# A change to a kernel

A Trainium2 kernel in raw Bass. Each change is traced through the code before it is run; then its result is given, and at the end why.

## The inputs

From the reference program:

~~~python
kernel_name = 'mk_gnn_preln_d2_gnn_r32_5f2463'
~~~

The reference program's inputs, by name, type and shape:

~~~text
x: float32 [3125, 128]
src: int32 [103125]
dst: int32 [103125]
edge_weight: float32 [103125]
L0_gnn_W_S_w: float32 [128, 128]
L0_gnn_W_S_b: float32 [128]
L0_gnn_W_N_w: float32 [128, 128]
L0_gnn_W_N_b: float32 [128]
L1_gnn_Wq: float32 [128, 128]
L1_gnn_bq: float32 [128]
L1_gnn_Wk: float32 [128, 128]
L1_gnn_bk: float32 [128]
L1_gnn_Wv: float32 [128, 128]
L1_gnn_bv: float32 [128]
L1_gnn_Ws: float32 [128, 128]
L1_gnn_bs: float32 [128]
~~~

## The kernel

This version passes the check below. Parts that the changes do not touch are left out, as marked.

~~~python
import math
from contextlib import ExitStack
import numpy as np
import concourse.bass as bass
from concourse import mybir
ALU = mybir.AluOpType
ACT = mybir.ActivationFunctionType
AX = mybir.AxisListType.X
AXY = mybir.AxisListType.XY
F32 = mybir.dt.float32
BF16 = mybir.dt.bfloat16
I32 = mybir.dt.int32
P = 128
N = 3125
D = 128
E = 103125
NT = -(-N // P)
NP = NT * P
EPS = 1e-5
CHUNK = 256
NCH = -(-E // CHUNK)
EP = NCH * CHUNK
EC = EP // P
PAD_NODE = 1 << 20
TAIL = P
SLOTS = P
WORDS = 5
W_KEY, W_LO, W_W = 0, 1, 2
QN = 32
NQ = NP // (2 * QN)
NB = -(-NQ // 4)
NW = NB
WG = [(0, 2), (2, 3), (5, 3), (8, 3), (11, 2)]
LN_ACT = 17
LN_DVE = NT - LN_ACT
KEYS = 2 * NT
GP = 8
PW = 1024 // GP
TWO = 2
BLOCKS = 4
HOTS = BLOCKS + 1
NG = QN // GP
FIELDS = 5
F_KEY, F_LO, F_W = 0, 1, 2
assert sum(n for _, n in WG) == NW
assert EC * P == EP and NQ % 2 == 0 and 2 * KEYS <= PW
TINY = 2.0 ** -60
EULER = math.e
STEEP = 2.0 ** 60
FLOOR = 2.0 ** 60
PC = [(a, min(4, NT - a)) for a in range(0, NT, 4)]
NPC = len(PC)
TURNS = (((0, 1), (2, 3), (4, 5), (6,)), ((0, 1), (2, 3), (4, 5), (6,)))
SUMS = ((None, 0, 1, 2), (3, 4, 5, 6))
ADDS = (((4, 5), (6, None)), ((0, 1), (2, 3)))
LAST = NT // 2
TAIL_SUMS = ((LAST - 1, 3), (LAST - 1, 4), (LAST, 0), (LAST, 1), (LAST - 1, 5), (LAST, 2), (LAST - 1, 6), (LAST, 3), (LAST, 4),
             (LAST, 5), (LAST, 6))
TAIL_TURNS = {0: (0, 1), 1: (2,), 2: (3,), 4: (4,), 5: (5,), 6: (6,)}
TAIL_FROM = NPC * (LAST - 1) + 3
SLOTS0 = 2 * NG
assert NPC < SLOTS0 and NPC % 2 == 1 and NT % 2 == 1
HC = 5
NC = NT // HC
CW = HC * P
assert NC * HC == NT
SG = [(0, 6), (6, 6), (12, 6), (18, 8)]
NTP = NT + 1
NSG = len(SG)
RING = 4
LOOP_FROM, LOOPS = 3, (NT - 4) // RING
LOOP_TO = LOOP_FROM + LOOPS * RING
STEPS = NT + 3
assert sum(n for _, n in SG) == NTP and all(n % 2 == 0 for _, n in SG) and NSG % 2 == 0 and LOOP_TO < NT
TG = [(a, min(4, NT - a)) for a in range(0, NT, 4)]
FD = 640
NF = NP // FD
FH = FD // 2
def build_gnn(nc, x, dst, dst_next, dst_far, dst_rows, samples, src, edge_weight, ids, consts, slow_iota,
              ws_t, wn_t, wq, wk, wv, wskip, b_s, b_n, bq, bk, bv, b_skip, out):
    outer = ExitStack()
    with outer:
        def sem(name):
            return outer.enter_context(nc.semaphore(name))
        def sb(stack, name, shape, dt=F32):
            return stack.enter_context(nc.sbuf_tensor(name, shape, dt))
        records = nc.dram_tensor("records", (EP + TAIL, WORDS), F32).ap()
        gt = nc.dram_tensor("gt", (NT, P, NT, P), F32).ap()
        wt = nc.dram_tensor("wt", (NT, P, NT, P), F32).ap()
        bank = [outer.enter_context(nc.psum_tensor(f"bank{i}", [P, 2, 512], F32)) for i in range(4)]
        def ps(i):
            return bank[i // 2][:, i % 2, :]
# ... lines 93 to 108 left out
        WS_, WN_, WQ_, WK_, WV_, WX_ = range(6)
        kt3 = kT[:].rearrange("p (t f) -> p t f", t=NT)
        hT3 = hT[:].rearrange("p (t f) -> p t f", t=NT)
        qt3 = qT[:].rearrange("p (t f) -> p t f", t=NT)
        stage_end = sem("stage_end")
        s_samp, s_dst, s_src, s_w, s_const, s_x, s_wts = (
            sem(n) for n in ("s_samp", "s_dst", "s_src", "s_w", "s_const", "s_x", "s_wts"))
        v_step = sem("v_step")
        s_ewx = sem("s_ewx")
        s_idx = sem("s_idx")
        s_chunk = [sem(f"s_chunk{g}") for g in range(len(WG))]
        s_start = sem("s_start")
        s_win = [sem(f"s_win{g}") for g in range(len(WG))]
        s_split = sem("s_split")
        s_part = sem("s_part")
# ... lines 124 to 130 left out
        s_recst = sem("s_recst")
        s_bad = sem("s_bad")
        s_badsum = sem("s_badsum")
        s_flag = sem("s_flag")
        s_xin = sem("s_xin")
        s_xt = sem("s_xt")
        s_xtev = sem("s_xtev")
        s_init = sem("s_init")
        s_id = sem("s_id")
        s_tab = sem("s_tab")
        s_x0 = sem("s_x0")
        s_sum = sem("s_sum")
        s_std = sem("s_std")
        s_ln = sem("s_ln")
        s_xn = sem("s_xn")
        s_tp = sem("s_tp")
        s_hT = sem("s_hT")
        s_hn = sem("s_hn")
        s_hnev = sem("s_hnev")
        def end_stage(eng, k):
            eng.drain().then_inc(stage_end, 1)
            eng.wait_ge(stage_end, 5 * (k - 1))
        def start_slow(eng):
            eng.drain().then_inc(slow_start, 1)
            eng.wait_ge(slow_start, 5)
        s1 = ExitStack()
        win_stack = ExitStack()
        xt = sb(win_stack, "xt", [P, FIELDS, NB * P], BF16)
        lo_tab = sb(win_stack, "lo_tab", [P, P, TWO], BF16)
        key_tab = sb(win_stack, "key_tab", [P, KEYS, TWO], BF16)
        ctab = sb(s1, "ctab", [P, 2 * P + KEYS])
        samp_f = sb(s1, "samp_f", [P, NCH])
        junk = sb(s1, "junk", [P, 6, NCH], BF16)
        dst_i = sb(s1, "dst_i", [P, EC], I32)
        dstn_i = sb(s1, "dstn_i", [P, EC], I32)
        dstf_i = sb(s1, "dstf_i", [P, EC], I32)
        odd_i = sb(s1, "odd_i", [P, EC], I32)
        src_i = sb(s1, "src_i", [P, EC], I32)
        w_in = sb(s1, "w_in", [P, EC])
        src_lo = sb(s1, "src_lo", [P, EC], I32)
        src_hi = sb(s1, "src_hi", [P, EC], I32)
# ... lines 172 to 208 left out
        ln_c = sb(s2, "ln_c", [P, 2, 2, HC])
# ... lines 210 to 213 left out
        f_w = sb(s2f, "f_w", [P, EC])
        f_i = sb(s2f, "f_i", [P, 2, EC], I32)
        f_dnum = sb(s2f, "f_dnum", [P, FD])
        f_snum = sb(s2f, "f_snum", [P, P])
        f_oh = sb(s2f, "f_oh", [P, P])
        f_od = sb(s2f, "f_od", [P, 2, FD])
        f_g = sb(s2f, "f_g", [P, 2, FD])
        s2f.close()
        win_stack.close()
        onehot = sem("onehot")
        groups = sem("groups")
        evacs = sem("evacs")
        st = [sem("st0"), sem("st1")]
        fs_load, fs_exp, fs_cvt, fs_num, fs_oh, fs_used, fs_mm, fs_ev, fs_st, fs_free = (
            sem(n) for n in ("fs_load", "fs_exp", "fs_cvt", "fs_num", "fs_oh", "fs_used", "fs_mm", "fs_ev", "fs_st", "fs_free"))
        s34 = ExitStack()
        vals = sb(s34, "vals", [P, NT, D + 1])
        turned, l0_ev, l0_mm, l0_add = (sem(n) for n in ("turned", "l0_ev", "l0_mm", "l0_add"))
        fs_wl = [sem("fs_wl0"), sem("fs_wl1")]
        ln_step, xn_scaled, xn_ready, ln_std, ln_inv, ln_done, xn_turned, hc_ready = (
            sem(n) for n in ("ln_step", "xn_scaled", "xn_ready", "ln_std", "ln_inv", "ln_done", "xn_turned", "hc_ready"))
        k_mm, q_mm, v_mm, skip_mm, proj_a, proj_v, s_qb = (
            sem(n) for n in ("k_mm", "q_mm", "v_mm", "skip_mm", "proj_a", "proj_v", "s_qb"))
        s4 = ExitStack()
        mx = sb(s4, "mx", [P, P])
        mcol = sb(s4, "mcol", [P, 1])
        diag = sb(s4, "diag", [P, P])
        mbc = sb(s4, "mbc", [P, 2, P])
        rden = sb(s4, "rden", [P, 2, 1])
        pre = sb(s4, "pre", [P, 2, D])
        pos = sb(s4, "pos", [P, 2, D])
        neg = sb(s4, "neg", [P, 2, D])
        res = sb(s4, "res", [P, 2, D])
        sm = sb(s4, "sm", [P, RING, NTP * P])
        gl_sb = sb(s4, "gl_sb", [P, RING, NTP * P])
        s4.close()
        s34.close()
        gl = [sem(f"gl{k}") for k in range(RING)]
        seeded, primed, pad_ready = sem("seeded"), sem("primed"), sem("pad_ready")
# ... lines 253 to 259 left out
        def score_bank(g):
            return bank[g % 2][:].rearrange("p a b -> p (a b)")
        def twos(v, a, n):
            return sm[:, v % 2, a * P:(a + n) * P].rearrange("p (k d i) -> p k d i", d=P, i=2)
        def weights(v, a, n):
            return sm[:, 2 + v % 2, a * P:(a + n) * P]
        def live(t):
            return not isinstance(t, int) or 0 <= t < NT
        def window_field(b, f):
            return xin[:, b, :] if f == F_KEY else win4[:, b, :, 2 * (W_LO + f - F_LO) + 1]
        def pair(i):
            return bank[i][:].rearrange("p a b -> p (a b)")
        @block.sync
        def _(sp):
# ... lines 274 to 290 left out
            for s, n in ((groups, 2 * NG), (evacs, 4), (st[0], 16), (st[1], 16), (turned, NPC + 1), (l0_ev, 2),
                         (l0_mm, 2 * NPC), (l0_add, NPC + 2), (masked, 2), (num_ready, RING), (mbc_ready, 1), (sub_done, 2 * NSG),
                         (pre_ready, 2), (out_ready, 2), (out_st[0], 16), (out_st[1], 16),
                         (fs_used, 1), (fs_ev, 4), (fs_free, 1)):
# ... lines 295 to 302 left out
            def load_w(t, v):
                tile = sp.snap(t) if not isinstance(t, int) else t
                sp.wait_ge(turned, NPC * t + 1)
                sp.dma_start(wst[v][:],
                             wt[bass.ds(tile, 1), :, :, :].rearrange("b p h n -> (b p) (h n)")).then_inc(fs_wl[v], 16)
            with sp.If(fast):
                def store_tile(i, v):
                    tile = sp.snap(i * 2 + v)
                    sp.wait_ge(evacs, 4 + (i * 2 + v + 1) * (4 * NG))
                    sp.dma_start(gt[bass.ds(tile, 1), :, :, :].rearrange("b p h n -> (b p) (h n)"),
                                 gst[v][:].rearrange("p h n -> p (h n)")).then_inc(st[v], 16)
# ... lines 314 to 320 left out
                start_slow(sp)
                sp.dma_start(f_i[:, 0, :], dst.rearrange("(p c) -> p c", p=P)).then_inc(fs_load, 16)
                sp.dma_start(f_i[:, 1, :], src.rearrange("(p c) -> p c", p=P)).then_inc(fs_load, 16)
                sp.dma_start(f_w[:], edge_weight.rearrange("(p c) -> p c", p=P)).then_inc(fs_load, 16)
                sp.dma_start(f_dnum[:], slow_iota).then_inc(fs_load, 16)
                fq = FD // P
                with sp.Fori(0, NF) as c:
                    with sp.Fori(0, NT) as h:
                        sp.wait_ge(fs_ev, (c * NT + h) * 4 + 8)
                        for table, k in ((gt, 0), (wt, 1)):
                            sp.dma_start(
                                table[bass.ds(c * fq, fq), :, bass.ds(h, 1), :].rearrange("b p h n -> p (b h) n"),
                                f_g[:, k, :].rearrange("p (b n) -> p b n", n=P)).then_inc(fs_st, 16)
                        sp.wait_ge(fs_st, (c * NT + h) * 32 + 32)
                        sp.sem_inc(fs_free, 1)
                with sp.Fori(0, NT // 2) as i:
                    load_w(i * 2, 0)
                    load_w(i * 2 + 1, 1)
                load_w(NT - 1, 0)
            end_stage(sp, 2)
            def load_g(t, v):
                tile = t if isinstance(t, int) else sp.snap(t)
                if not isinstance(t, int) or t >= RING:
                    sp.wait_ge(masked, 2 + (t - RING + 1) * NSG)
                sp.dma_start(gl_sb[:, v, 0:NT * P], gt[bass.ds(tile, 1), :, :, :].rearrange("b p h n -> (b p) (h n)")).then_inc(gl[v], 16)
            for t in range(RING):
                load_g(t, t)
            def store_rows(t, u):
                sp.wait_ge(out_ready, 2 + t + 1)
                if isinstance(t, int):
                    rows = min(P, N - t * P)
                    sp.dma_start(out[t * P:t * P + rows, :], res[0:rows, u, :]).then_inc(out_st[u], 16)
                else:
                    sp.dma_start(out[bass.ds(sp.snap(t * P), P), :], res[:, u, :]).then_inc(out_st[u], 16)
            load_g(RING, 0)
            with sp.Fori(0, (NT - 5) // RING) as i:
                for k in range(RING):
                    load_g(i * RING + k + 5, (k + 5) % RING)
                    store_rows(i * RING + k, k % 2)
# ... lines 360 to 364 left out
        def _(pool):
# ... lines 366 to 377 left out
            pool.wait_ge(s_flag, 1)
            fast = pool.value_load(flag[0:1, 0:1], min_val=0, max_val=1)
            def neighbour_features():
                pool.wait_ge(s_wts, 16 * 12)
                for n, (a, k) in enumerate(TG):
                    pool.wait_ge(s_hnev, n + 1)
                    pool.tensor_tensor(hv[:, a:a + k, :], hv[:, a:a + k, :], brow[:, 0:1, :].to_broadcast([P, k, D]),
                                       ALU.add).then_inc(s_hvb, 1)
            with pool.If(fast):
                pool.wait_ge(s_recst, 32)
                for g, (a, n) in enumerate(WG):
                    pool.wait_ge(s_start, g + 1)
                    for k in range(a, a + n):
                        pool.indirect_dma_start(win[:, k, :], None, records,
                                                bass.IndirectOffsetOnAxis(start_i[:, k:k + 1], 0)).then_inc(s_win[g], 16)
                neighbour_features()
            with pool.Else():
                neighbour_features()
                start_slow(pool)
            def normalise_chunk(d):
                pool.wait_ge(ln_done, d + 1)
                if d >= 2:
                    pool.wait_ge(xn_turned, d - 1)
                inv, shift = (ln_c[:, d % 2, r, :].unsqueeze(2).to_broadcast([P, HC, D]) for r in range(2))
                pool.tensor_tensor(xn[:, d % 2, :, :], xs[:, d * HC:(d + 1) * HC, :], inv, ALU.mult).then_inc(xn_scaled, 1)
                pool.wait_ge(xn_scaled, d + 1)
                pool.tensor_tensor(xn[:, d % 2, :, :], xn[:, d % 2, :, :], shift, ALU.add).then_inc(xn_ready, 1)
            normalise_chunk(0)
            normalise_chunk(1)
            end_stage(pool, 2)
            pool.memset(vals[:, :, D:D + 1], 1.0).then_inc(pad_ready, 1)
            pool.memset(gl_sb[:, :, NT * P:NTP * P], -FLOOR).then_inc(pad_ready, 1)
            for d in range(2, NC):
                normalise_chunk(d)
            def subtract_max(t, v):
                pool.wait_ge(mbc_ready, 1 + t + 1)
                for a, n in SG:
                    part = twos(v, a, n)
                    top = mbc[:, v % 2, :].unsqueeze(1).unsqueeze(3).to_broadcast([P, n // 2, P, 2])
                    pool.tensor_tensor(part, part, top, ALU.subtract).then_inc(sub_done, 1)
            def elu_rows(t, u, uses):
                pool.wait_ge(pos_ready, t + 1)
                pool.wait_ge(out_st[u], 16 * uses + 16)
                pool.tensor_tensor(res[:, u, :], pos[:, u, :],
                                   xs[:, bass.ds(t, 1), :].rearrange("p t f -> p (t f)"), ALU.add).then_inc(pos_step, 1)
                pool.wait_ge(pos_step, t + 1)
                pool.wait_ge(elu_exp, 3 * t + 3)
                pool.tensor_tensor(res[:, u, :], res[:, u, :], neg[:, u, :], ALU.add).then_inc(out_ready, 1)
            def pool_step(t, v, uses):
                if live(t - 1):
                    subtract_max(t - 1, (v - 1) % RING)
                if live(t - 3):
                    elu_rows(t - 3, (v - 3) % 2, uses)
# ... lines 431 to 438 left out
        def _(act):
# ... lines 440 to 465 left out
            def normalise(n):
                a, k = TG[n]
                for t in range(a, a + k):
                    ins = nc.scalar.activation(kt3[:, t, :], xs[:, t, :], ACT.Relu, bias=nmean[:, t:t + 1],
                                               scale=mean[:, t:t + 1])
                ins.then_inc(s_xn, 1)
            def copy_turned(n):
                a, k = TG[n]
                act.wait_ge(s_tp, n + 1)
                nc.scalar.copy(hT[:, a * P:(a + k) * P], ps(n % 2)[:, 0:k * P]).then_inc(s_hT, 1)
            def act_features(from_, to):
                for n in range(from_, to):
                    if n < len(TG):
                        normalise(n)
                    if n >= 1:
                        copy_turned(n - 1)
            def act_neighbours(from_, to):
                for n in range(from_, to):
                    a, k = TG[n]
                    act.wait_ge(s_hn, n + 1)
                    nc.scalar.copy(hv[:, a:a + k, :].rearrange("p t f -> p (t f)"), ps(6 + n % 2)[:, 0:k * D]).then_inc(s_hnev, 1)
            def take_windows(from_, to):
                for b in range(WG[from_][0], sum(WG[to - 1])):
                    act.wait_ge(s_xt, b + 1)
                    nc.scalar.copy(xt[:, :, b * P:(b + 1) * P],
                                   ps(4 + b % 2).bitcast(BF16)[:, 0:FIELDS * P].rearrange("p (f n) -> p f n", f=FIELDS)
                                   ).then_inc(s_xtev, 1)
            def root(d):
                act.wait_ge(ln_step, d * 3 + 3)
                nc.scalar.activation(ln_c[:, d % 2, 0, :], mv[:, :, 1], ACT.Sqrt, bias=eps_col[:, 0:1]).then_inc(ln_std, 1)
            def act_piece(s, w, j, q, used=None):
                a, n = PC[j][0], PC[j][1] * P
                at = (w + j) % 2
                act.wait_ge(turned, NPC + 1 + NPC * s + j + 1)
                act.wait_ge(l0_mm, used or NPC * (q + 1) + j + 1)
                nc.scalar.copy(wsb[w][:, a * P:a * P + n], ps(4 + at)[:, 0:n]).then_inc(l0_ev, 1)
            act.wait_ge(s_ln, 3)
            act.wait_ge(s_wts, 16 * 12)
            with act.If(fast):
                def evacuate(t, v, uses, j):
                    u, g = j // NG, j % NG
                    if j == 0:
                        act.wait_ge(st[v], uses * 16 + 16)
                        act.wait_ge(turned, NPC * t + 1)
                    act.wait_ge(groups, 2 * NG + t * SLOTS0 + j + 1)
                    cells = pair(g % 2).rearrange("p (j c) -> p j c", c=PW)
                    node = u * 2 * QN + g * 2 * GP
                    counts = cells[:, :, 0:KEYS].rearrange("p j (s h) -> p h j s", s=2)
# ... lines 514 to 517 left out
                def act_tile(t, v, uses, p):
                    for j in range(SLOTS0):
                        evacuate(t, v, uses, j)
                        if isinstance(t, int) and t == 0 and j == 3:
                            act_neighbours(4, len(TG))
                            take_windows(1, 3)
                        if isinstance(t, int) and t == 0 and j == 7:
                            take_windows(3, 5)
                        if p is not None and j % 2 == 1:
                            for piece in TURNS[v][j // 2]:
                                act_piece(t - 1, 1 - v, piece, p)
                act_features(0, 3)
                take_windows(0, 1)
                act_features(3, len(TG) + 1)
                act_neighbours(0, 4)
                act_tile(0, 0, 0, None)
                act_tile(1, 1, 0, 0)
                act_tile(2, 0, 1, 0)
                with act.Fori(1, NT // 2) as i:
                    act_tile(i * 2 + 1, 1, i, i)
                    act_tile(i * 2 + 2, 0, i + 1, i)
                for j in range(NPC):
                    used = 2 * NPC + TAIL_FROM + TAIL_SUMS.index((LAST - 1, j)) + 1 if j >= 3 else None
                    act_piece(NT - 1, 0, j, LAST, used)
                    if j >= NPC - 2:
                        root(j - NPC + 2)
            with act.Else():
                act_features(0, len(TG) + 1)
                act_neighbours(0, len(TG))
                start_slow(act)
                act.wait_ge(fs_load, 64)
                nc.scalar.activation(f_w[:], f_w[:], ACT.Exp, scale=-1.0).then_inc(fs_exp, 1)
                with act.Fori(0, NF) as c:
                    with act.Fori(0, NT) as h:
                        act.wait_ge(fs_mm, c * NT + h + 1)
                        act.wait_ge(fs_free, c * NT + h + 1)
                        for a in range(2):
                            nc.scalar.activation(f_g[:, 0, a * FH:(a + 1) * FH], ps(a)[:, 0:FH], ACT.Ln,
                                                 bias=tiny_col[:, 0:1], scale=EULER).then_inc(fs_ev, 1)
                            nc.scalar.copy(f_g[:, 1, a * FH:(a + 1) * FH], ps(2 + a)[:, 0:FH]).then_inc(fs_ev, 1)
                def act_turn(s, w):
                    for j in range(NPC):
                        act_piece(s, w, j, s - 1)
                with act.Fori(0, NT // 2) as i:
                    act_turn(i * 2, 0)
                    act_turn(i * 2 + 1, 1)
                act_turn(NT - 1, 0)
                root(0)
                root(1)
            end_stage(act, 2)
            def seed(t, v, turn, g):
                a, n = SG[g][0], min(SG[g][1], NT - SG[g][0])
                act.wait_ge(gl[v], turn * 16 + 16)
                act.wait_ge(masked, t * NSG + g + 1)
                nc.scalar.activation(score_bank(g)[:, 0:n * P], gl_sb[:, v, a * P:(a + n) * P], ACT.Relu,
                                     scale=-STEEP).then_inc(seeded, 1)
            def take_chunk(d):
                act.wait_ge(xn_turned, d + 1)
                if d >= 2:
                    act.wait_ge(skip_mm, d - 1)
                nc.scalar.activation(hc[:, d % 2, :], pair(1)[:, 0:CW], ACT.Relu).then_inc(hc_ready, 1)
            root(2)
            act.wait_ge(s_qb, 1)
            take_chunk(0)
            for d in range(NC):
                cols = slice(d * CW, (d + 1) * CW)
                if d + 1 < NC:
                    take_chunk(d + 1)
                act.wait_ge(k_mm, d + 1)
                nc.scalar.activation(kT[:, cols], pair(2)[:, 0:CW], ACT.Identity, bias=bcol[:, 1:2]).then_inc(proj_a, 1)
                act.wait_ge(q_mm, d + 1)
                nc.scalar.activation(qT[:, cols], pair(0)[:, 0:CW], ACT.Identity, bias=bcol[:, 2:3],
                                     scale=-float(D) ** -0.5).then_inc(proj_a, 1)
                if d + 3 < NC:
                    root(d + 3)
            def elu(d, u):
                part = neg[:, u, :]
                act.wait_ge(pre_ready, 2 + d + 1)
                act.wait_ge(out_ready, d + 1)
                nc.scalar.activation(part, pre[:, u, :], ACT.Relu, scale=-1.0).then_inc(elu_exp, 1)
                nc.scalar.activation(pos[:, u, :], pre[:, u, :], ACT.Relu).then_inc(pos_ready, 1)
                act.wait_ge(elu_exp, 3 * d + 1)
                nc.scalar.activation(part, part, ACT.Exp, scale=-1.0).then_inc(elu_exp, 1)
                act.wait_ge(elu_exp, 3 * d + 2)
                nc.scalar.activation(part, part, ACT.Identity, bias=-1.0).then_inc(elu_exp, 1)
            def act_step(t, v, turn):
                def next_seed(g):
                    if live(t + 1):
                        seed(t + 1, (v + 1) % RING, turn + (v + 1) // RING, g)
# ... lines 607 to 635 left out
        def _(dve):
            steps = [0]
            def step(ins):
                ins.then_inc(v_step, 1)
                steps[0] += 1
                dve.wait_ge(v_step, steps[0])
            V = nc.vector
            dve.wait_ge(s_samp, 16)
            dve.wait_ge(s_const, 32)
            def look_up(g):
                a, n = WG[g]
                for k in range(a, a + n):
                    last = V.tensor_scalar(junk[:, k - a, 0:NCH], samp_f[:], nid[:, 0, k:k + 1], 0.0, ALU.is_lt, ALU.add,
                                           accum_out=cnt[:, k:k + 1])
                    steps[0] += 1
                    last.then_inc(v_step, 1)
                dve.wait_ge(v_step, steps[0])
                step(V.tensor_scalar(first[:, a:a + n], cnt[:, a:a + n], -1.0, 0.0, ALU.add, ALU.max))
                V.tensor_copy(first_i[:, a:a + n], first[:, a:a + n]).then_inc(s_idx, 1)
            def count_chunks(g):
                a, n = WG[g]
                dve.wait_ge(s_chunk[g], 16 * n)
                for k in range(a, a + n):
                    last = V.tensor_scalar(junk[:, k - a, 0:CHUNK], chunk[:, k, :], nid[:, 0, k:k + 1], 0.0, ALU.is_lt,
                                           ALU.add, accum_out=cnt2[:, k:k + 1])
                    steps[0] += 1
                    last.then_inc(v_step, 1)
                dve.wait_ge(v_step, steps[0])
                step(V.scalar_tensor_tensor(out=start_f[:, a:a + n], in0=first[:, a:a + n], scalar=float(CHUNK),
                                            in1=cnt2[:, a:a + n], op0=ALU.mult, op1=ALU.add))
                V.tensor_copy(start_i[:, a:a + n], start_f[:, a:a + n]).then_inc(s_start, 1)
# ... lines 667 to 715 left out
            def open_windows(g):
                a, n = WG[g]
                dve.wait_ge(s_win[g], 16 * n)
                blocks = slice(a, a + n)
                V.tensor_tensor(xin[:, blocks, :], win32[:, blocks, :, W_KEY],
                                nid[:, 1, blocks].unsqueeze(2).to_broadcast([P, n, SLOTS]), ALU.subtract).then_inc(s_xin, 1)
            dve.wait_ge(s_flag, 1)
            fast = dve.value_load(flag[0:1, 0:1], min_val=0, max_val=1)
            def add_sum(q, j, first=False):
                a, n = PC[j]
                dve.wait_ge(l0_mm, 2 * NPC + NPC * q + j + 1)
                part, rows = ps(6 + j % 2)[:, 0:n * P], kt3[:, a:a + n, :]
                if first:
                    V.tensor_tensor(rows, part.rearrange("p (t f) -> p t f", f=D),
                                    brow[:, 3:4, :].to_broadcast([P, n, D]), ALU.add).then_inc(l0_add, 1)
                else:
                    dve.wait_ge(l0_add, 3 + NPC * q + j)
                    flat = kT[:, a * P:(a + n) * P]
                    V.tensor_tensor(flat, flat, part, ALU.add).then_inc(l0_add, 1)
            def tiles(d):
                return slice(d * HC, (d + 1) * HC)
            def rows_in(i):
                return pair(i)[:, 0:CW].rearrange("p (t f) -> p t f", f=D)
            def statistics(d):
                flat = xs[:, tiles(d), :].rearrange("p t f -> p (t f)")
                V.scalar_tensor_tensor(out=flat, in0=kT[:, d * CW:(d + 1) * CW], scalar=0.0, in1=flat, op0=ALU.max,
                                       op1=ALU.add).then_inc(ln_step, 1)
                dve.wait_ge(ln_step, d * 3 + 1)
                for j in range(HC):
                    ins = V.bn_stats(stats[:, j, :], xs[:, d * HC + j, :])
                ins.then_inc(ln_step, 1)
                dve.wait_ge(ln_step, d * 3 + 2)
                for j in range(HC):
                    ins = V.bn_aggr(mv[:, j, :], stats[:, j, :])
                ins.then_inc(ln_step, 1)
            def inverse(d):
                inv, shift = (ln_c[:, d % 2, r, :] for r in range(2))
                if d >= 2:
                    dve.wait_ge(xn_ready, d - 1)
                dve.wait_ge(ln_std, d + 1)
                V.reciprocal(inv, inv).then_inc(ln_inv, 1)
                dve.wait_ge(ln_inv, d + 1)
                V.scalar_tensor_tensor(out=shift, in0=mv[:, :, 0], scalar=-1.0, in1=inv, op0=ALU.mult,
                                       op1=ALU.mult).then_inc(ln_done, 1)
            def first_chunks(k, adds):
                if k == 0:
                    dve.wait_ge(l0_add, adds)
                    statistics(0)
                if k == 1:
                    inverse(0)
                    dve.wait_ge(l0_add, adds)
                    statistics(1)
                if k == 2:
                    inverse(1)
                    dve.wait_ge(l0_add, adds)
                    statistics(2)
            def tail_sum(i):
                q, j = TAIL_SUMS[i]
                a, n = PC[j]
                before = TAIL_SUMS.index((q - 1, j)) + TAIL_FROM if q == LAST and j >= 3 else NPC * (q - 1) + j
                dve.wait_ge(l0_mm, 2 * NPC + TAIL_FROM + i + 1)
                dve.wait_ge(l0_add, NPC + 2 + before + 1)
                flat = kT[:, a * P:(a + n) * P]
                V.tensor_tensor(flat, flat, ps(6 + (i + 1) % 2)[:, 0:n * P], ALU.add).then_inc(l0_add, 1)
            with dve.If(fast):
                def quad(t, v, u, p, first=False):
                    q = t * 2 + u
                    dve.wait_ge(groups, (q + 1) * NG)
                    def along(f, n):
                        row = xt[:, f, bass.ds(q * QN, QN)].rearrange("p (m i) -> p m i", i=TWO)
                        return row.unsqueeze(2).to_broadcast([P, QN // TWO, n, TWO])
                    def table(tab, n):
                        return tab[:].unsqueeze(1).to_broadcast([P, QN // TWO, n, TWO])
                    def block(b):
                        return oh_key[:, u, :, b * KEYS:(b + 1) * KEYS, :]
                    V.tensor_tensor(block(0), along(F_KEY, KEYS), table(key_tab, KEYS), ALU.is_equal).then_inc(onehot, 1)
                    early, late = ADDS[v][u] if p is not None else (None, None)
                    if early is not None:
                        add_sum(p, early, first)
# ... lines 795 to 800 left out
                def dve_tile(t, v, p, first=False):
                    quad(t, v, 0, p, first)
                    quad(t, v, 1, p, first)
# ... lines 804 to 807 left out
                open_windows(1)
                open_windows(2)
                quad(0, 0, 1, None)
                open_windows(3)
                open_windows(4)
                dve_tile(1, 1, None)
                dve.wait_ge(s_xtev, NB)
                dve_tile(2, 0, None)
                dve_tile(3, 1, 0, first=True)
                dve_tile(4, 0, 0, first=True)
                dve_tile(5, 1, 1)
                with dve.Fori(3, NT // 2) as i:
                    dve_tile(i * 2, 0, i - 2)
                    dve_tile(i * 2 + 1, 1, i - 1)
                dve_tile(NT - 1, 0, NT // 2 - 2)
                for j in range(3):
                    add_sum(LAST - 1, j)
                for i in range(len(TAIL_SUMS)):
                    tail_sum(i)
                    if i in (3, 5):
                        first_chunks(i // 2 - 1, NPC + 2 + TAIL_FROM + i + 1)
                first_chunks(2, NPC + 2 + TAIL_FROM + len(TAIL_SUMS))
            with dve.Else():
                start_slow(dve)
                dve.wait_ge(fs_load, 64)
                V.tensor_copy(f_dst[:], f_i[:, 0, :]).then_inc(fs_cvt, 1)
                V.tensor_copy(f_src[:], f_i[:, 1, :]).then_inc(fs_cvt, 1)
                V.tensor_copy(f_snum[:], f_dnum[:, 0:P]).then_inc(fs_cvt, 1)
                dve.wait_ge(fs_cvt, 3)
                dve.wait_ge(fs_exp, 1)
                def next_numbers(t, by):
                    V.tensor_scalar(t[:], t[:], float(by), None, ALU.add).then_inc(fs_num, 1)
                    dve.wait_ge(fs_num, 1)
                    dve.sem_clear(fs_num)
                with dve.Fori(0, NF):
                    with dve.Fori(0, NT):
                        with dve.Fori(0, EC) as t:
                            dve.wait_ge(fs_used, 1)
                            dve.sem_clear(fs_used)
                            V.tensor_scalar(f_oh[:], f_snum[:], f_src[:, bass.ds(t, 1)], None, ALU.is_equal).then_inc(fs_oh, 1)
                            V.tensor_scalar(f_od[:, 0, :], f_dnum[:], f_dst[:, bass.ds(t, 1)], None,
                                            ALU.is_equal).then_inc(fs_oh, 1)
                            V.tensor_scalar(f_od[:, 1, :], f_dnum[:], f_dst[:, bass.ds(t, 1)], f_w[:, bass.ds(t, 1)],
                                            ALU.is_equal, ALU.mult).then_inc(fs_oh, 1)
                        next_numbers(f_snum, P)
                    next_numbers(f_snum, -NP)
                    next_numbers(f_dnum, FD)
                for j in range(NPC):
                    add_sum(0, j, first=True)
                with dve.Fori(1, NT - 1) as s:
                    for j in range(NPC):
                        add_sum(s, j)
                for j in range(NPC):
                    add_sum(NT - 1, j)
                for k in range(3):
                    first_chunks(k, NPC + 2 + NPC * NT)
            end_stage(dve, 2)
            V.tensor_scalar(bcol[:, 2:3], bcol[:, 0:1], -float(D) ** -0.5, None, ALU.mult).then_inc(s_qb, 1)
            for d in range(NC):
                if d + 2 < NC:
                    inverse(d + 2)
                if d + 3 < NC:
                    statistics(d + 3)
                dve.wait_ge(v_mm, d + 1)
                V.tensor_tensor(vals[:, tiles(d), 0:D], rows_in(3), brow[:, 1:2, :].to_broadcast([P, HC, D]),
                                ALU.add).then_inc(proj_v, 1)
                dve.wait_ge(skip_mm, d + 1)
                V.tensor_tensor(hT3[:, tiles(d), :], rows_in(3), brow[:, 2:3, :].to_broadcast([P, HC, D]),
                                ALU.add).then_inc(proj_v, 1)
            def mask(t, v, g):
                a, n = SG[g]
                dve.wait_ge(s_ready, t * NSG + g + 1)
                if not isinstance(t, int) or t >= 2:
                    dve.wait_ge(exp_done, (t - 2) * NSG + g + 1)
                V.tensor_tensor(twos(v, a, n).rearrange("p k d i -> p k i d"),
                                gl_sb[:, v, a * P:(a + n) * P].rearrange("p (k i d) -> p k i d", d=P, i=2),
                                score_bank(g)[:, 0:n * P].rearrange("p (k i d) -> p k i d", d=P, i=2),
                                ALU.subtract).then_inc(masked, 1)
# ... lines 886 to 918 left out
            dve.wait_ge(pad_ready, 2)
            dve.wait_ge(proj_v, 2 * NC)
            for t in range(LOOP_FROM):
                dve_step(t, t % RING, 0)
# ... lines 923 to 928 left out
        def _(pe):
            T = nc.tensor
# ... lines 931 to 938 left out
            def turn_features(from_, to):
                for n in range(from_, to):
                    a, k = TG[n]
                    pe.wait_ge(s_xn, n + 1)
                    if n >= 2:
                        pe.wait_ge(s_hT, n - 1)
                    for j in range(k):
                        ins = T.transpose(ps(n % 2)[:, j * P:(j + 1) * P], kt3[:, a + j, :], ident[:])
                    ins.then_inc(s_tp, 1)
            def turn_windows(from_, to):
                for g in range(from_, to):
                    a, n = WG[g]
                    pe.wait_ge(s_xin, g + 1)
                    for b in range(a, a + n):
                        if b >= 2:
                            pe.wait_ge(s_xtev, b - 1)
                        for f in range(FIELDS):
                            ins = T.transpose(ps(4 + b % 2).bitcast(BF16)[:, f * P:(f + 1) * P], window_field(b, f), ident_b[:])
                        ins.then_inc(s_xt, 1)
            def pe_neighbours(from_, to):
                pe.wait_ge(s_wts, 16 * 12)
                for n in range(from_, to):
                    a, k = TG[n]
                    pe.wait_ge(s_hT, n + 1)
                    if n >= 2:
                        pe.wait_ge(s_hnev, n - 1)
                    for j in range(k):
                        ins = T.matmul(ps(6 + n % 2)[:, j * D:(j + 1) * D], hT[:, (a + j) * P:(a + j + 1) * P], wts[:, WN_, :],
                                       start=True, stop=True)
                    ins.then_inc(s_hn, 1)
            def pe_turn(s, w, j, by_node):
                a, n = PC[j]
                at = (w + j) % 2
                pe.wait_ge(l0_ev, NPC * s + j + 1)
                for h in range(n):
                    if by_node:
                        tile = wst[w][:].rearrange("p (n h) -> p n h", h=NT)[:, :, a + h]
                    else:
                        tile = wst[w][:, (a + h) * P:(a + h + 1) * P]
                    ins = T.transpose(ps(4 + at)[:, h * P:(h + 1) * P], tile, ident[:])
                ins.then_inc(turned, 1)
            def pe_sum(q, j, parts, first=False, at=None):
                a, k = PC[j]
                if first and j == 0:
                    pe.wait_ge(s_hnev, len(TG))
                    pe.wait_ge(s_hvb, len(TG))
                if at is None:
                    pe.wait_ge(l0_add, NPC + 2 + NPC * q + max(j - 1, 0))
                else:
                    pe.wait_ge(l0_add, NPC + 2 + TAIL_FROM + at - 1)
                for s, w in parts:
                    pe.wait_ge(l0_ev, 2 + NPC * s + j + 1)
                for h in range(k):
                    cols = slice((a + h) * P, (a + h + 1) * P)
                    to = ps(6 + (j if at is None else at + 1) % 2)[:, h * P:(h + 1) * P]
                    if first:
                        T.matmul(to, hT[:, cols], wts[:, WS_, :], start=True, stop=False, skip_group_check=True)
                    for n, (s, w) in enumerate(parts):
                        ins = T.matmul(to, wsb[w][:, cols], hv[:, bass.ds(s, 1), :].rearrange("p t f -> p (t f)"),
                                       start=n == 0 and not first, stop=n == len(parts) - 1, skip_group_check=True)
                ins.then_inc(l0_mm, 1)
            with pe.If(fast):
# ... lines 1001 to 1014 left out
                def pe_pair(p, j, first=False):
                    pe_sum(p, j, [(p * 2, 0), (p * 2 + 1, 1)], first)
                def pe_turns(s, w, pieces):
                    for j in pieces:
                        if j == 0:
                            pe.wait_ge(evacs, 4 + (s + 1) * 2 * SLOTS0)
                        pe_turn(s, w, j, True)
                def pe_tile(t, v, p, before=True, first=False):
                    for j in range(0, SLOTS0, 2):
                        pe_group(t, j)
                        pe_group(t, j + 1)
                        if isinstance(t, int) and t == 0 and j == 2:
                            pe_neighbours(4, len(TG))
                            turn_windows(1, 3)
                        if isinstance(t, int) and t == 0 and j == 6:
# ... lines 1030 to 1034 left out
                        if before:
                            pe_turns(t - 1, 1 - v, TURNS[v][j // 2])
                turn_features(0, 3)
                turn_windows(0, 1)
                turn_features(3, len(TG))
                pe_neighbours(0, 4)
                pe.wait_ge(s_hT, len(TG))
                pe_tile(0, 0, None, before=False)
                pe_tile(1, 1, None)
# ... lines 1044 to 1048 left out
                pe_tile(NT - 1, 0, NT // 2 - 1)
                for i, (q, j) in enumerate(TAIL_SUMS):
                    parts = [(s, s % 2) for s in range(2 * q, min(2 * q + 2, NT))]
                    pe_sum(q, j, parts, at=i)
                    pe_turns(NT - 1, 0, TAIL_TURNS.get(i, ()))
            with pe.Else():
                turn_features(0, len(TG))
                pe_neighbours(0, len(TG))
                start_slow(pe)
                def edge_column(first, tiles_before=None):
                    pe.wait_ge(fs_oh, 3)
                    pe.sem_clear(fs_oh)
                    if first:
                        pe.wait_ge(fs_ev, tiles_before * 4 + 4)
                    for k in range(2):
                        for a in range(2):
                            ins = T.matmul(ps(2 * k + a)[:, 0:FH], f_oh[:], f_od[:, k, a * FH:(a + 1) * FH], start=first,
                                           stop=False, skip_group_check=True)
                    ins.then_inc(fs_used, 1)
                with pe.Fori(0, NF) as c:
                    with pe.Fori(0, NT) as h:
                        edge_column(True, c * NT + h)
                        with pe.Fori(1, EC):
                            edge_column(False)
                        pe.drain().then_inc(fs_mm, 1)
                def pe_tile_slow(s, w, uses, first=False):
                    pe.wait_ge(fs_wl[w], uses * 16 + 16)
                    for j in range(NPC + 1):
                        if j < NPC:
                            pe_turn(s, w, j, False)
                        if j >= 1:
                            pe_sum(s, j - 1, [(s, w)], first)
                pe_tile_slow(0, 0, 0, first=True)
                pe_tile_slow(1, 1, 0)
                with pe.Fori(1, NT // 2) as i:
                    pe_tile_slow(i * 2, 0, i)
                    pe_tile_slow(i * 2 + 1, 1, i)
                pe_tile_slow(NT - 1, 0, NT // 2)
            end_stage(pe, 2)
            def across(i, w, d, done):
                for a, n in ((0, 4 * P), (4 * P, CW - 4 * P)):
                    ins = T.matmul(pair(i)[:, a:a + n], wts[:, w, :], hc[:, d % 2, a:a + n], start=True, stop=True)
                ins.then_inc(done, 1)
            def down(i, w, d, done):
                for j in range(HC):
                    ins = T.matmul(pair(i)[:, j * D:(j + 1) * D], hc[:, d % 2, j * P:(j + 1) * P], wts[:, w, :], start=True, stop=True)
                ins.then_inc(done, 1)
            def turn_chunk(d):
                pe.wait_ge(xn_ready, d + 1)
                for j in range(HC):
                    ins = T.transpose(pair(1)[:, j * P:(j + 1) * P], xn[:, d % 2, j, :], ident[:])
                ins.then_inc(xn_turned, 1)
            turn_chunk(0)
            for d in range(NC):
                pe.wait_ge(hc_ready, d + 1)
                if d + 1 < NC:
                    turn_chunk(d + 1)
                if d >= 1:
                    pe.wait_ge(proj_a, d * 2 - 1)
                across(2, WK_, d, k_mm)
                if d >= 1:
                    pe.wait_ge(proj_v, d * 2)
                down(3, WV_, d, v_mm)
                if d >= 1:
                    pe.wait_ge(proj_a, d * 2)
                across(0, WQ_, d, q_mm)
                pe.wait_ge(proj_v, d * 2 + 1)
                down(3, WX_, d, skip_mm)
            pe.wait_ge(proj_a, 2 * NC)
            for i in range(4):
                for j in range(4):
                    ins = T.matmul(ps(i)[:, j * P:(j + 1) * P], ident_b[:], ident_b[:], start=j == 0, stop=j == 3,
                                   skip_group_check=True)
            ins.then_inc(primed, 1)
            def scores(t, v, g):
                a, n = SG[g]
                pe.wait_ge(seeded, t * NSG + g + 1)
                for j in range(min(n, NT - a)):
                    ins = T.matmul(score_bank(g)[:, j * P:(j + 1) * P], kT[:, (a + j) * P:(a + j + 1) * P],
                                   qT[:, bass.ds(t * P, P)], start=False, stop=True, skip_group_check=True)
                ins.then_inc(s_ready, 1)
            def values(t, v, g):
                a, n = SG[g]
                pe.wait_ge(exp_done, t * NSG + g + 1)
                if g == 0:
                    pe.wait_ge(pre_ready, t + 1)
                for h in range(a, min(a + n, NT)):
                    ins = T.matmul(ps(4 + v % 2)[:, 0:D + 1], weights(v, h, 1), vals[:, h, :], start=h == 0,
                                   stop=h == NT - 1)
                if g == NSG - 1:
                    ins.then_inc(num_ready, 1)
# ... lines 1140 to 1164 left out
            scores(0, 0, 1)
            pe.wait_ge(proj_v, 2 * NC)
            pe.wait_ge(pad_ready, 2)
            for t in range(LOOP_FROM):
# ... lines 1169 to 1174 left out
def _layout(a, pad, value):
    return np.concatenate([a, np.full((pad,) + a.shape[1:], value, a.dtype)])
def kernel(x, src, dst, edge_weight, L0_gnn_W_S_w, L0_gnn_W_S_b, L0_gnn_W_N_w, L0_gnn_W_N_b, L1_gnn_Wq, L1_gnn_bq,
# ... lines 1178 to 1209 left out
    args = {k: nc.dram_tensor(f"in_{k}", v.shape, mybir.dt.from_np(v.dtype), kind="ExternalInput").ap()
            for k, v in arrays.items()}
    out = nc.dram_tensor("out_0", (N, D), F32, kind="ExternalOutput").ap()
# ... lines 1213 to 1216 left out
~~~

## The check

Each version is built for the chip and then run in the instruction-level simulator with its race detector on. The run must end, and the outputs must be finite and agree with the reference within bounds. A version can fail by a data race, a semaphore race, a deadlock, NaN or inf, wrong values, a read of memory that it has not written, or a refusal by the build. The simulator fills memory that was never written with NaN and refuses most reads of bytes that still belong to an earlier tile. The race detector takes semaphore waits and drains, with what follows from them, as order. Queue order serves between TensorE's matmuls and transposes, except in the row-tile case below; on another engine it does not order a compute instruction's write after an earlier compute instruction's read, whatever the distance. It also counts as data races, when nothing orders them, two engines on one PSUM bank and 32-partition quadrant, reads included; two matmuls from different row tiles of one tiling mode into one bank and quadrant; and two Pool instructions in which different Q7 cores both read or both write the same 16 partitions, the cores being counted from each operand's start partition. A wait on an engine's compute instruction covers its earlier compute instructions. Most reads of SBUF or PSUM bytes last written under another tensor's name are refused, padding included.

## Change 1, to the kernel above

~~~diff
--- before.py
+++ after.py
@@ -50,7 +50,7 @@
 FLOOR = 2.0 ** 60
 PC = [(a, min(4, NT - a)) for a in range(0, NT, 4)]
 NPC = len(PC)
-TURNS = (((0, 1), (2, 3), (4, 5), (6,)), ((0, 1), (2, 3), (4, 5), (6,)))
+TURNS = (((0, 1), (2, 3), (4, 5), (6,)), ((0, 1), (2, 3), (4,), (5, 6)))
 SUMS = ((None, 0, 1, 2), (3, 4, 5, 6))
 ADDS = (((4, 5), (6, None)), ((0, 1), (2, 3)))
 LAST = NT // 2
@@ -147,9 +147,8 @@
         s_hT = sem("s_hT")
         s_hn = sem("s_hn")
         s_hnev = sem("s_hnev")
-        def end_stage(eng, k):
+        def end_stage(eng):
             eng.drain().then_inc(stage_end, 1)
-            eng.wait_ge(stage_end, 5 * (k - 1))
         def start_slow(eng):
             eng.drain().then_inc(slow_start, 1)
             eng.wait_ge(slow_start, 5)
@@ -230,6 +229,7 @@
         vals = sb(s34, "vals", [P, NT, D + 1])
         turned, l0_ev, l0_mm, l0_add = (sem(n) for n in ("turned", "l0_ev", "l0_mm", "l0_add"))
         fs_wl = [sem("fs_wl0"), sem("fs_wl1")]
+        sums_added = sem("sums_added")
         ln_step, xn_scaled, xn_ready, ln_std, ln_inv, ln_done, xn_turned, hc_ready = (
             sem(n) for n in ("ln_step", "xn_scaled", "xn_ready", "ln_std", "ln_inv", "ln_done", "xn_turned", "hc_ready"))
         k_mm, q_mm, v_mm, skip_mm, proj_a, proj_v, s_qb = (
@@ -337,7 +337,8 @@
                     load_w(i * 2, 0)
                     load_w(i * 2 + 1, 1)
                 load_w(NT - 1, 0)
-            end_stage(sp, 2)
+            end_stage(sp)
+            sp.wait_ge(stage_end, 5)
             def load_g(t, v):
                 tile = t if isinstance(t, int) else sp.snap(t)
                 if not isinstance(t, int) or t >= RING:
@@ -394,6 +395,7 @@
             with pool.Else():
                 neighbour_features()
                 start_slow(pool)
+            end_stage(pool)
             def normalise_chunk(d):
                 pool.wait_ge(ln_done, d + 1)
                 if d >= 2:
@@ -404,11 +406,11 @@
                 pool.tensor_tensor(xn[:, d % 2, :, :], xn[:, d % 2, :, :], shift, ALU.add).then_inc(xn_ready, 1)
             normalise_chunk(0)
             normalise_chunk(1)
-            end_stage(pool, 2)
+            for d in range(2, NC):
+                normalise_chunk(d)
+            pool.wait_ge(stage_end, 5)
             pool.memset(vals[:, :, D:D + 1], 1.0).then_inc(pad_ready, 1)
             pool.memset(gl_sb[:, :, NT * P:NTP * P], -FLOOR).then_inc(pad_ready, 1)
-            for d in range(2, NC):
-                normalise_chunk(d)
             def subtract_max(t, v):
                 pool.wait_ge(mbc_ready, 1 + t + 1)
                 for a, n in SG:
@@ -539,8 +541,6 @@
                 for j in range(NPC):
                     used = 2 * NPC + TAIL_FROM + TAIL_SUMS.index((LAST - 1, j)) + 1 if j >= 3 else None
                     act_piece(NT - 1, 0, j, LAST, used)
-                    if j >= NPC - 2:
-                        root(j - NPC + 2)
             with act.Else():
                 act_features(0, len(TG) + 1)
                 act_neighbours(0, len(TG))
@@ -562,9 +562,9 @@
                     act_turn(i * 2, 0)
                     act_turn(i * 2 + 1, 1)
                 act_turn(NT - 1, 0)
-                root(0)
-                root(1)
-            end_stage(act, 2)
+            end_stage(act)
+            root(0)
+            root(1)
             def seed(t, v, turn, g):
                 a, n = SG[g][0], min(SG[g][1], NT - SG[g][0])
                 act.wait_ge(gl[v], turn * 16 + 16)
@@ -736,18 +736,26 @@
                 return slice(d * HC, (d + 1) * HC)
             def rows_in(i):
                 return pair(i)[:, 0:CW].rearrange("p (t f) -> p t f", f=D)
-            def statistics(d):
+            def add_sums(d):
                 flat = xs[:, tiles(d), :].rearrange("p t f -> p (t f)")
                 V.scalar_tensor_tensor(out=flat, in0=kT[:, d * CW:(d + 1) * CW], scalar=0.0, in1=flat, op0=ALU.max,
                                        op1=ALU.add).then_inc(ln_step, 1)
+            def moments(d):
                 dve.wait_ge(ln_step, d * 3 + 1)
                 for j in range(HC):
                     ins = V.bn_stats(stats[:, j, :], xs[:, d * HC + j, :])
                 ins.then_inc(ln_step, 1)
+            def gather_moments(d):
+                if d >= 1:
+                    dve.wait_ge(ln_done, d)
                 dve.wait_ge(ln_step, d * 3 + 2)
                 for j in range(HC):
                     ins = V.bn_aggr(mv[:, j, :], stats[:, j, :])
                 ins.then_inc(ln_step, 1)
+            def statistics(d):
+                add_sums(d)
+                moments(d)
+                gather_moments(d)
             def inverse(d):
                 inv, shift = (ln_c[:, d % 2, r, :] for r in range(2))
                 if d >= 2:
@@ -757,18 +765,6 @@
                 dve.wait_ge(ln_inv, d + 1)
                 V.scalar_tensor_tensor(out=shift, in0=mv[:, :, 0], scalar=-1.0, in1=inv, op0=ALU.mult,
                                        op1=ALU.mult).then_inc(ln_done, 1)
-            def first_chunks(k, adds):
-                if k == 0:
-                    dve.wait_ge(l0_add, adds)
-                    statistics(0)
-                if k == 1:
-                    inverse(0)
-                    dve.wait_ge(l0_add, adds)
-                    statistics(1)
-                if k == 2:
-                    inverse(1)
-                    dve.wait_ge(l0_add, adds)
-                    statistics(2)
             def tail_sum(i):
                 q, j = TAIL_SUMS[i]
                 a, n = PC[j]
@@ -824,9 +820,17 @@
                     add_sum(LAST - 1, j)
                 for i in range(len(TAIL_SUMS)):
                     tail_sum(i)
-                    if i in (3, 5):
-                        first_chunks(i // 2 - 1, NPC + 2 + TAIL_FROM + i + 1)
-                first_chunks(2, NPC + 2 + TAIL_FROM + len(TAIL_SUMS))
+                    if i == 3:
+                        dve.wait_ge(l0_add, NPC + 2 + TAIL_FROM + i + 1)
+                        add_sums(0)
+                    if i == 4:
+                        moments(0)
+                    if i == 5:
+                        gather_moments(0)
+                    if i == 7:
+                        add_sums(1)
+                    if i == 9:
+                        moments(1)
             with dve.Else():
                 start_slow(dve)
                 dve.wait_ge(fs_load, 64)
@@ -859,9 +863,16 @@
                         add_sum(s, j)
                 for j in range(NPC):
                     add_sum(NT - 1, j)
-                for k in range(3):
-                    first_chunks(k, NPC + 2 + NPC * NT)
-            end_stage(dve, 2)
+                dve.wait_ge(l0_add, NPC + 2 + NPC * NT)
+                statistics(0)
+                add_sums(1)
+                moments(1)
+            end_stage(dve)
+            inverse(0)
+            gather_moments(1)
+            inverse(1)
+            dve.drain().then_inc(sums_added, 1)
+            statistics(2)
             V.tensor_scalar(bcol[:, 2:3], bcol[:, 0:1], -float(D) ** -0.5, None, ALU.mult).then_inc(s_qb, 1)
             for d in range(NC):
                 if d + 2 < NC:
@@ -1084,7 +1095,7 @@
                     pe_tile_slow(i * 2, 0, i)
                     pe_tile_slow(i * 2 + 1, 1, i)
                 pe_tile_slow(NT - 1, 0, NT // 2)
-            end_stage(pe, 2)
+            end_stage(pe)
             def across(i, w, d, done):
                 for a, n in ((0, 4 * P), (4 * P, CW - 4 * P)):
                     ins = T.matmul(pair(i)[:, a:a + n], wts[:, w, :], hc[:, d % 2, a:a + n], start=True, stop=True)
@@ -1108,6 +1119,8 @@
                 across(2, WK_, d, k_mm)
                 if d >= 1:
                     pe.wait_ge(proj_v, d * 2)
+                else:
+                    pe.wait_ge(sums_added, 1)
                 down(3, WV_, d, v_mm)
                 if d >= 1:
                     pe.wait_ge(proj_a, d * 2)
~~~

### Trace

1. Hunks in order.
- TURNS[1]: pieces (4,), (5, 6) replace (4, 5), (6,); touches `turned`, `l0_ev`, ps(4), ps(5), wsb.
- `end_stage` keeps its drain and increment but loses `wait_ge(stage_end, 5)`. New semaphore `sums_added`.
- SP: the wait on 5 is kept separately.
- Pool: `end_stage(pool)` moves above chunks 0 and 1; all five chunks run, then the wait on 5, then the memsets of vals and gl_sb.
- ACT: root(0) and root(1) move after `end_stage(act)`; no wait on 5.
- DVE: `statistics` is split in three; `first_chunks` goes; pieces run between tail sums; inverse(0), gather_moments(1), inverse(1), a drain on `sums_added` and statistics(2) follow `end_stage(dve)`.
- PE: no wait on 5; at d=0 `sums_added` guards `down(3, ...)`.

2. TURNS. Does the later piece 5 break the alternation on ps(4) and ps(5)? For w=0, piece 4 uses ps(4), 5 uses ps(5), 6 uses ps(4). `pe.wait_ge(l0_ev, NPC * s + j + 1)` makes piece 6 wait for the evacuation of piece 4, issued one j-pair earlier. PE and ACT read the same table in the same piece order, 0 to 6, so the counts agree. pe_tile, pe_group and evacuate are partly left out; on the printed lines this closes.

3. ln_step counts in the fast path. i=3: add_sums(0) gives 1. i=4: moments(0) waits 1, gives 2. i=5: gather_moments(0) waits 2, gives 3. i=7: add_sums(1) gives 4. i=9: moments(1) waits 4, gives 5. After the stage: gather_moments(1) waits ln_done 1 and ln_step 5, gives 6. statistics(2) gives 7, 8, 9. root(0), root(1), root(2) wait for 3, 6, 9. The slow path yields 3, 4, 5 in the same order, so the counts agree.

4. Does add_sums(1) at i=7 read finished kT columns? Chunk 1 is tiles 5 to 9, pieces 1 and 2; their last additions are tail sums 3 and 5. TAIL_FROM = 7*11+3 = 80 and NPC+2 = 9, so tail sum 5 brings l0_add to 95. tail_sum(7) waits on the l0_mm of PE's sum 7, and that `pe_sum` waited `NPC + 2 + TAIL_FROM + at - 1` = 95. The order follows through PE. Chunk 0 has its explicit wait.

5. mv and stats. gather_moments(1) overwrites mv after `dve.wait_ge(ln_done, d)` = 1, which follows inverse(0), itself after ln_std 1, hence after root(0) read mv. gather_moments(2) waits ln_done 2 likewise. moments(1) overwrites stats after ln_step 4, which covers gather_moments(0). Both closed by those waits.

6. PSUM without the barrier. turn_chunk(0) writes pair(1), where ACT evacuated counts. It waits xn_ready 1, which follows ln_done 1, then ln_std 1 from root(0), behind ACT's drain. So ACT's stage-2 reads of pairs 0, 1 and 2 precede it. Pair 3 (ps(6), ps(7)) is read by DVE tail sums; ln_done 1 comes after `end_stage(dve)`, and `pe.wait_ge(sums_added, 1)` also guards it. Closed.

7. Is there a cycle, since Pool reaches its wait on 5 only after five chunks? Every engine increments stage_end before any new dependence on stage 3; Pool increments before chunk 0. Chunk 4 needs ln_done 5 and xn_turned 3. PE's loop needs hc_ready, proj_a and proj_v, none of which needs pad_ready. DVE and PE wait for pad_ready only after the loop. No cycle appears.

8. vals, hc and kT. DVE writes vals only after v_mm 1, whose chain runs through DVE, ACT, Pool and PE past their own stage-2 work. SP's last stores from gst lie partly in left-out lines, as do hc's and xn's placements; these are not judged. The gl_sb writers still wait for 5.

9. ln_c has two slots, `ln_c[:, d % 2, r, :]`. Writers are `root(d)` on ACT (r=0) and `inverse(d)` on DVE (both r); the last reader is normalise_chunk(d) on Pool. Chunk 0 and chunk 2 share slot 0. What orders Pool's read for chunk 0 before root(2)?
 - Pool: `pool.wait_ge(ln_done, 1)`, then `tensor_tensor(xn[:, 0], xs[...], inv, ALU.mult)` reads ln_c[:, 0, 0, :], incrementing xn_scaled; the add increments xn_ready to 1.
 - ACT: root(0), root(1), then `root(2)`: `act.wait_ge(ln_step, 9)` and a Sqrt written into ln_c[:, 0, 0, :]. These are the same bytes.
 - In the base, Pool ran chunks 0 and 1 before its drain and ACT waited stage_end 5 before root(2), so the barrier was that order. Now Pool's drain lies before chunk 0, and ACT has no wait on 5.

10. Could ln_step 9 carry the order? It comes from DVE's gather_moments(2). DVE before that: inverse(0) waits ln_std 1 and ln_inv 1; gather_moments(1) waits ln_done 1; inverse(1) waits ln_std 2; its `if d >= 2: dve.wait_ge(xn_ready, d - 1)` is skipped for d=0 and 1; statistics(2) waits ln_step 7 and 8 and ln_done 2. None is incremented by Pool. The drain for `sums_added` covers DVE alone. inverse(2), which waits xn_ready 1, comes after statistics(2) and needs root(2)'s own ln_std 3.

11. Could ACT's own earlier waits carry it? Between its end_stage and root(2) there are only ln_step 3 and 6. `take_chunk(0)`, which waits xn_turned 1 and thus xn_ready 1, is issued after root(2). The Trainium skill's architecture page says the engines are parallel and synchronise only through semaphores. So Pool's read of slot 0 and ACT's write into it are unordered, even if Pool usually finishes first.

12. Other slot reuses. root(3) writes slot 1 after take_chunk(1) waited xn_turned 2, which follows Pool's chunk 1. root(4) follows take_chunk(2). Those hold; only root(2) is exposed.

13. Weighing. Counts, PSUM banks, tail sums and progress hold on the printed lines. The unordered pair, Pool's chunk-0 multiply against ACT's root(2) on ln_c[:, 0, 0, :], exists on both branches and on every schedule, since no semaphore path joins them. Wrong values would need Pool to run late, which is only possible. The forecast is a data race on ln_c.

Verdict before the run: it fails with a data race (chance of passing: 5 in 100).

### Result

The version failed with a data race.

~~~text
RaceCondition: Single-core race (core 0)
WRITE(ln_c) without proper synchronization with prior op READ(ln_c) which is Pool instruction #46, but this WRITE is only synchronized with Pool instructions through #45.
Prior Instruction I-492 :  PL TensorTensor wait:S[ln_done]>=1 out=[dt.float32@xn_set:[[1280, 128], [1, 640]]] in=[dt.float32@xs_set:[[3200, 128], [1, 640]], dt.float32@ln_c_set:[[20, 128], [1, 5], [0, 128]]] op=AluOpType.mult  update:S[xn_scaled]++1
Current Instruction I-1414 : ACT Activation wait:S[ln_step]>=9 out=[dt.float32@ln_c_set:[[20, 128], [1, 5]]] in=[dt.float32@mv_set+1:[[10, 128], [2, 5]], dt.float32@eps_col_set:[[1, 128], [1, 1]], 1, 0] func=ActivationFunctionType.Sqrt  update:S[ln_std]++1
~~~

## Trying a fix

Steps 9 to 11 found this fault: the message's ACT write on ln_step>=9 is root(2), and Pool instruction #46 is chunk 0's multiply. A wait on xn_ready >= d - 1 inside root(d) supplies the missing order for every reused slot, without restoring the barrier.

~~~diff
--- before.py
+++ after.py
@@ -494,4 +494,6 @@
                                    ).then_inc(s_xtev, 1)
             def root(d):
+                if d >= 2:
+                    act.wait_ge(xn_ready, d - 1)
                 act.wait_ge(ln_step, d * 3 + 3)
                 nc.scalar.activation(ln_c[:, d % 2, 0, :], mv[:, :, 1], ACT.Sqrt, bias=eps_col[:, 0:1]).then_inc(ln_std, 1)
~~~

root(2) now waits for chunk 0's add, which Pool issues after the multiply, so both are covered. That chunk needs only root(0) and inverse(0), so no cycle forms; root(3) and root(4) wait for counts that take_chunk already implies. The remaining risk is a second unordered pair hidden by the first: the placements of hc, vals and qT against SP's last stores from gst are in left-out lines. A pass is likely. Chance of passing: 84 in 100.

The patched version passed the check.

The pass confirms that the wait before `root(2)` closes the reported race; it settles nothing for a chip, where the patched version was not run. It cures the fault and keeps the change whole, so it gives up only `root(2)` running ahead of Pool's chunk 0. The cause speaks of "the missing order for every reused slot", but only `root(2)` lacked it: `take_chunk(1)` and `take_chunk(2)` already ordered `root(3)` and `root(4)`.

## Why change 1 failed

A write that reuses a buffer slot must be ordered after every earlier read of that slot; here the read that was left unordered is on another engine. The rule comes from the check and from the Trainium skill's architecture page, by which engines run in parallel and synchronise only through semaphores. Before the change the `stage_end` barrier protected these bytes. On a chip the pair is equally unordered, and a late Pool could multiply by chunk 2's root; no chip was run.

The trace in hindsight. The forecast before the first run was right. Steps 9 to 11 decided it: the shared slot, the lost barrier, and the walk through `ln_step` 9 that meets no Pool increment. Step 12 holds too: of the reused slots only the one that `root(2)` writes was exposed.

Step 2 holds on its bank order: `pe_turn` for piece 6 waits for `l0_ev` of NPC * s + 7, which takes in the two initial counts and the evacuation of piece 4.

Steps 2 and 8 left doubts that rest on left-out lines. The patched version's pass settles them for the simulator, on the branch that the run took.

To carry over. When a stage barrier is moved or dropped, list every buffer whose reuse it ordered, and for each rewrite find the order that remains from the last readers, by semaphore waits or drains, as for `ln_c` between Pool and ACT here.
